# A change to a kernel

A Trainium2 kernel in raw Bass. Each change is traced through the code before it is run; then its result is given, and at the end why.

## The inputs

From the reference program:

~~~python
kernel_name = 'mk_gnn_preln_d4_gnn_r32_31e075'
~~~

The reference program's inputs, by name, type and shape:

~~~text
x: float32 [3125, 128]
src: int32 [50000]
dst: int32 [50000]
L0_gnn_W_lin: float32 [128, 128]
L0_gnn_W_agg: float32 [128, 128]
L1_gnn_W_l1: float32 [256, 128]
L1_gnn_b_l1: float32 [256]
L1_gnn_W_r1: float32 [256, 128]
L1_gnn_W_l2: float32 [256, 256]
L1_gnn_b_l2: float32 [256]
L1_gnn_W_r2: float32 [256, 256]
L1_gnn_res1_W: float32 [256, 128]
L1_gnn_res1_b: float32 [256]
L1_gnn_res2_W: float32 [256, 128]
L1_gnn_res2_b: float32 [256]
L1_gnn_fc1_W: float32 [256, 256]
L1_gnn_fc1_b: float32 [256]
L1_gnn_fc2_W: float32 [256, 256]
L1_gnn_fc2_b: float32 [256]
L1_gnn_fc3_W: float32 [128, 256]
L1_gnn_fc3_b: float32 [128]
L2_gnn_W_self: float32 [128, 128]
L2_gnn_b_self: float32 [128]
L2_gnn_W_nei: float32 [128, 128]
L2_gnn_b_nei: float32 [128]
L3_gnn_W: float32 [128, 128]
L3_gnn_W_self: float32 [128, 128]
L3_gnn_a_in: float32 [4, 64]
L3_gnn_a_out: float32 [4, 64]
L3_gnn_bias: float32 [128]
L3_gnn_ln_gamma: float32 [128]
L3_gnn_ln_beta: float32 [128]
~~~

## The kernel

This version passes the check below. Parts that the changes do not touch are left out, as marked.

~~~python
from contextlib import ExitStack
import numpy as np
import concourse.bass as bass
from concourse import mybir
F32 = mybir.dt.float32
F16 = mybir.dt.float16
BF16 = mybir.dt.bfloat16
I32 = mybir.dt.int32
ALU = mybir.AluOpType
ACT = mybir.ActivationFunctionType
AX_X = mybir.AxisListType.X
P = 128
N_NODES, N_EDGES, D = 3125, 50000, 128
TILES = -(-N_NODES // P)
NP_ = TILES * P
TAIL = N_NODES - (TILES - 1) * P
EP = 125
EC = N_EDGES // EP
GROUP = 8
# ... lines 20 to 23 left out
GROUPS = 2 * STEPS
LAP = 4
LAPS = GROUPS // LAP
AHEAD_OH, AHEAD_T = 3, 2
BLK = 400
NBLK = NP_ // BLK
HEADS, HD = 4, 32
H1 = 256
SC = 4 * HEADS
SPLIT = 3
# ... lines 34 to 37 left out
DEG_COL = NP_
C_ID, C_TRI, C_TRII, C_IOTA, C_ONE, C_MASK = 0, 128, 256, 384, 384 + CHUNKS, 384 + CHUNKS + 128
# ... lines 40 to 54 left out
def linker(eng, sem):
    count = [0]
    def link(ins):
        count[0] += 1
        ins.then_inc(sem, 1)
        eng.wait_ge(sem, count[0])
    return link
def gnn_kernel(nc, edges, x_in, consts, weights, bias_cols, bias_rows, attn, out, dbg=None):
    with ExitStack() as ctx:
        def sb(name, shape, dt=F32):
            return ctx.enter_context(nc.sbuf_tensor(name, shape, dt))
        def sem(name):
            return ctx.enter_context(nc.semaphore(name))
        def dram(name, shape):
            return nc.dram_tensor(name, shape, F32, kind="Internal").ap()
        PS = ctx.enter_context(nc.psum_tensor("PS", [P, 8 * BANK], F32))
        cst = sb("cst", [P, C_ALL])
        ident, tri, tri_incl = cst[:, C_ID:C_ID + P], cst[:, C_TRI:C_TRI + P], cst[:, C_TRII:C_TRII + P]
# ... lines 73 to 80 left out
        hT = sb("hT", [P, NP_])
        big = sb("big", [P, 16000])
        rdeg = sb("rdeg", [P, NP_])
# ... lines 84 to 88 left out
        OH = sb("OH", [P, SLOTS, P])
        G_flat = G[:, :, :].rearrange("p s f -> p (s f)")
        narrow = [G[:, s, 0:D] for s in range(SLOTS)]
        aggT = big[:, 12800:16000]
        scr = big[:, 12800:16000].rearrange("p (t f) -> p t f", t=TILES)
        h1T = big[:, 0:6400].rearrange("p (c n) -> p c n", c=2)
        agg2T = big[:, 6400:12800].rearrange("p (c n) -> p c n", c=2)
        h1N = agg2T[:, 0, :].rearrange("p (t f) -> p t f", t=TILES)
# ... lines 97 to 101 left out
        parts = sb("parts", [P, 2, TILES, SPLIT * HEADS])
# ... lines 103 to 107 left out
        comb = rdeg[:, :].rearrange("p (t f) -> p t f", t=TILES)
# ... lines 109 to 111 left out
        RING2 = LAP
        ring2 = big[:, 0:RING2 * GROUP * D].rearrange("p (b j f) -> p b j f", b=RING2, j=GROUP)
# ... lines 114 to 116 left out
        ex = big[:, 13312:14976].rearrange("p (h k) -> p h k", h=HEADS)
# ... lines 118 to 128 left out
        st = sb("st", [P, 8, TILES])
# ... lines 130 to 157 left out
        A = work[0:EP, 0:U * CHUNKS].bitcast(F16).rearrange("p (g j c) -> p g j c", g=2, j=U)
        B = work[0:EP, U * CHUNKS:U * (CHUNKS + P)].bitcast(F16).rearrange("p (g j c) -> p g j c", g=2, j=U)
        wide = [(G_flat if s < GROUP else work)[:, s % GROUP * H1:(s % GROUP + 1) * H1] for s in range(SLOTS)]
        blk = work[:, 0:8 * BLK].rearrange("p (x o c n) -> p x o c n", x=2, o=2, c=2)
        T = {n: dram(f"T_{n}", [NP_, w]) for n, w in (("h0", D), ("h1", D), ("g", H1), ("h2", D))}
        T_att = [dram(f"T_att{d}", [NP_, D + SPLIT * HEADS]) for d in range(2)]
        spill = [dram(f"spill{d}", [P, CHUNKS * D]) for d in range(2)]
        loaded_edges = sem("loaded_edges")
        loaded_consts = sem("loaded_consts")
        loaded_x = sem("loaded_x")
        loaded_w = sem("loaded_w")
        loaded_b = sem("loaded_b")
        dve_step = sem("dve_step")
        act_step = sem("act_step")
        pool_step = sem("pool_step")
        eq_ready = sem("eq_ready")
        payload_ready = sem("payload_ready")
        perm0_used = sem("perm0_used")
        placed = sem("placed")
        rstd_ready = sem("rstd_ready")
        zeros_ready = sem("zeros_ready")
        x_cleared = sem("x_cleared")
        counts_ready = sem("counts_ready")
        counts_summed = sem("counts_summed")
        chunks_ready = sem("chunks_ready")
        chunks_summed = sem("chunks_summed")
        bounds_ready = sem("bounds_ready")
        tiles_summed = sem("tiles_summed")
        where_ready = sem("where_ready")
        perm_used = sem("perm_used")
        perm_done = sem("perm_done")
        sorted_ready = sem("sorted_ready")
        table_ready = sem("table_ready")
        table_stored = sem("table_stored")
        idx_ready = sem("idx_ready")
        landed = [sem(f"landed{i}") for i in range(SLOTS)]
        oh_ready = sem("oh_ready")
        used = [sem(f"used{i}") for i in range(2)]
# ... lines 196 to 202 left out
        diag_ready = sem("diag_ready")
        rdeg_summed = sem("rdeg_summed")
        agg_ready = sem("agg_ready")
# ... lines 206 to 240 left out
        ex_ready = sem("ex_ready")
        scaled_ready = sem("scaled_ready")
# ... lines 243 to 245 left out
        dve_link = linker(nc.vector, dve_step)
# ... lines 247 to 251 left out
        def place_dve(v, d, pause):
# ... lines 253 to 258 left out
            dve_link(v.tensor_tensor(m3, iota[0:EP, 0:TILES].unsqueeze(2).to_broadcast([EP, TILES, EC]),
                                     tl.unsqueeze(1).to_broadcast([EP, TILES, EC]), ALU.is_equal))
# ... lines 261 to 263 left out
            end, n, before, first = (cnt[0:EP, i, :] for i in range(4))
# ... lines 265 to 284 left out
            dve_link(v.scalar_tensor_tensor(tile_sel[:, d, :], past, neg_mask[0:TILES, :], since, ALU.mult, ALU.add))
# ... lines 286 to 290 left out
            dve_link(v.tensor_scalar(first, first, float(P), -1.0, ALU.mult, ALU.add))
            dve_link(v.tensor_tensor(first, first, before, ALU.add))
            dve_link(v.tensor_tensor(s3, s3, first.unsqueeze(2).to_broadcast([EP, TILES, EC]), ALU.add))
            pause(3)
            dve_link(v.tensor_tensor(s3, s3, m3, ALU.mult))
# ... lines 296 to 304 left out
            dve_link(v.tensor_scalar(ev_i[:, 2, :], o_i, 256.0, 1.0, ALU.mult, ALU.add))
# ... lines 306 to 310 left out
        def where_group(v, n, g, at, k):
            v.wait_ge(perm_used, n + 1)
            for j in range(U):
                c = bass.ds(at + j, 1)
                v.tensor_scalar(A[:, g, j, :], iota_h[0:EP, :], sort_v[:, 0, c], None, ALU.is_equal)
                last = v.tensor_scalar(B[:, g, j, :], iota_h[0:EP, 0:P], sort_v[:, 1, c], sort_v[:, 2 + k, c],
                                       ALU.is_equal, ALU.mult)
# ... lines 318 to 326 left out
        def decode_dve(v, d, lo, hi):
            dve_link(v.scalar_tensor_tensor(cmp_i[:, 0, :], hi, 1024.0, lo, ALU.mult, ALU.add))
# ... lines 329 to 332 left out
        def permute_dve(v):
            def group(i, g, first=False):
                if not first:
                    v.wait_ge(perm0_used, 4 * i + g - 3)
                for j in range(U0):
                    c = bass.ds((4 * i + g) * U0 + j, 1)
# ... lines 339 to 341 left out
                    else:
                        for k in range(2):
                            last = v.tensor_scalar(B0[:, g, j, k, :], iota_h[0:EP, 0:P], sort_v[:, 1, c],
                                                   sort_v[:, 2 + k, c], ALU.is_equal, ALU.mult)
# ... lines 346 to 348 left out
            with v.Fori(1, LAPS0) as i:
# ... lines 350 to 354 left out
        def permute_act(a):
            with a.Fori(0, LAPS0) as i:
                for g in range(4):
                    a.wait_ge(eq_ready, 4 * i + g + 1)
                    for j in range(ACT_COLS):
                        for k in range(2):
                            c = bass.ds((4 * i + g) * U0 + j, 1)
                            last = a.activation(B0[:, g, j, k, :], eq0[:, g, j, :], ACT.Copy, scale=sort_v[:, 2 + k, c])
                    last.then_inc(payload_ready, 1)
        def permute_pe(t):
            for k in (4, 5):
                clear_bank(t, k)
            with t.Fori(0, LAPS0) as i:
# ... lines 368 to 390 left out
        def round_act(a, r, d, then=None):
            def step(i, half, first):
                if r or not first:
                    a.wait_ge(used[half], base(r) + i)
                c = bass.ds(i * SLOTS + half * GROUP, GROUP)
                a.copy(idxbuf[:, half, :], idx[:, d, c]).then_inc(idx_ready, 1)
# ... lines 397 to 400 left out
            with a.Fori(1, STEPS) as i:
                for half in range(2):
                    step(i, half, False)
        def round_pool(p, r, table, slots):
            def step(i):
                for half in range(2):
                    p.wait_ge(idx_ready, 2 * (base(r) + i) + half + 1)
                    p.sem_inc(gathers_begun)
                    for j in range(GROUP):
                        s = half * GROUP + j
                        p.indirect_dma_start(out=slots[s], out_offset=None, in_=table[:, :],
                                             in_offset=bass.IndirectOffsetOnAxis(ap=idxbuf[:, half, j:j + 1], axis=0)) \
                            .then_inc(landed[s], 16)
            with p.Fori(0, STEPS) as i:
                step(i)
        def one_hots(v, r, d, i, half, first=False):
            if r or not first:
                v.wait_ge(used[half], base(r) + i)
            c = bass.ds(i * SLOTS + half * GROUP, GROUP)
            v.tensor_tensor(OH[:, half * GROUP:(half + 1) * GROUP, :],
                            iota[:, 0:P].unsqueeze(1).to_broadcast([P, GROUP, P]),
                            key[:, d, c].unsqueeze(2).to_broadcast([P, GROUP, P]), ALU.is_equal).then_inc(oh_ready, 1)
        def round_dve(v, r, d, begin=1):
# ... lines 424 to 427 left out
            if r < 2:
                last = BEHIND[r] + PASS_GROUPS // STEP_GROUPS
                with v.Fori(BEHIND[r], last) as i:
# ... lines 431 to 436 left out
            if begin < STEPS:
                with v.Fori(begin, STEPS) as i:
# ... lines 439 to 457 left out
        def round_pe(t, r, d, degrees):
            clear_psum(t)
            def step(i, behind):
                for half in range(2):
                    tiles = load_tiles(t, d, bass.ds(i * SLOTS + half * GROUP, GROUP))
                    t.wait_ge(oh_ready, 2 * (base(r) + i) + half + 1)
                    for j in range(GROUP):
                        s = half * GROUP + j
                        t.wait_ge(landed[s], 16 * (base(r) + i + 1))
                        last = add_to(t, PS[:, bass.ds(tiles[j] * P, P)], G[:, s, 0:D], OH[:, s, :])
                        if degrees:
                            last = add_to(t, PS[:, bass.ds(tiles[j] + DEG_COL, 1)], OH[:, s, :], ones[:, 0:1])
# ... lines 470 to 475 left out
            if r == 0:
                with t.Fori(0, 2) as i:
# ... lines 478 to 480 left out
            if r < 2:
                with t.Fori(begin, BEHIND[r]) as i:
# ... lines 483 to 486 left out
                with t.Fori(BEHIND[r], begin) as i:
                    step(i, True)
            if begin < STEPS:
                with t.Fori(begin, STEPS) as i:
# ... lines 491 to 494 left out
        def wide_pe(t, r, d):
            clear_psum(t)
            with t.Fori(0, STEPS) as i:
                for half in range(2):
                    tiles = load_tiles(t, d, bass.ds(i * SLOTS + half * GROUP, GROUP))
                    t.wait_ge(oh_ready, 2 * (base(r) + i) + half + 1)
                    for q in range(2):
# ... lines 502 to 508 left out
                        for j in range(q * QUAD, (q + 1) * QUAD):
                            s = half * GROUP + j
                            last = add_to(t, PS[:, bass.ds(tiles[j] * P, P)], wide[s][:, 0:D], OH[:, s, :])
# ... lines 512 to 515 left out
        def wide_dve(v, r, d):
            acc = agg2T[:, 1, :]
            v.memset(acc, 0.0).then_inc(added, 1)
            def add(i, half):
                tiles = load_tiles(v, d, bass.ds(i * SLOTS + half * GROUP, GROUP))
                for q in range(2):
                    v.wait_ge(chunks_here, 4 * i + 2 * half + q + 1)
                    for j in range(q * QUAD, (q + 1) * QUAD):
                        v.wait_ge(added, i * SLOTS + half * GROUP + j + 1)
                        where = acc[:, bass.ds(tiles[j] * P, P)]
# ... lines 526 to 529 left out
            with v.Fori(0, STEPS - 1) as i:
# ... lines 531 to 536 left out
            dve_link(v.tensor_tensor(acc, acc, rdeg[:, :], ALU.mult))
        def bc(a, n):
            return a.unsqueeze(2).to_broadcast([P, a.shape[1], n])
        def norm_dve(v, n, relu):
            src = x if relu else h
            dve_link(v.tensor_reduce(st[:, 0, :], src[:, :, :], AX_X, ALU.add))
            dve_link(v.tensor_scalar(st[:, 0, :], st[:, 0, :], 1.0 / D, None, ALU.mult))
            dve_link(v.tensor_tensor(h[:, :, :], src[:, :, :], bc(st[:, 0, :], D), ALU.subtract))
            dve_link(v.tensor_tensor(scr, h[:, :, :], h[:, :, :], ALU.mult))
            v.tensor_reduce(st[:, 1, :], scr, AX_X, ALU.add).then_inc(var_ready, 1)
            v.wait_ge(std_ready, n + 1)
            dve_link(v.reciprocal(st[:, 3, :], st[:, 2, :]))
            if relu:
                v.scalar_tensor_tensor(h[:, :, :], h[:, :, :], 0.0, bc(st[:, 3, :], D), ALU.max, ALU.mult) \
                    .then_inc(h_ready, 1)
            else:
                dve_link(v.tensor_tensor(h[:, :, :], h[:, :, :], bc(st[:, 3, :], D), ALU.mult))
        def first_norm(p):
            halves = rdeg[:, :].rearrange("p (t f) -> p t f", t=TILES)
# ... lines 556 to 561 left out
            pool_link(fold(x, st[:, 0:1, :].rearrange("p a t -> p t a")))
            pool_link(p.tensor_scalar(st[:, 0, :], st[:, 0, :], 1.0 / D, None, ALU.mult))
            pool_link(p.tensor_tensor(h[:, :, :], x[:, :, :], bc(st[:, 0, :], D), ALU.subtract))
            pool_link(p.tensor_tensor(halves, h[:, :, :], h[:, :, :], ALU.mult))
            fold(halves, st[:, 1:2, :].rearrange("p a t -> p t a")).then_inc(var_ready, 1)
            p.wait_ge(rstd_ready, 1)
            pool_link(p.tensor_scalar(h[:, :, :], h[:, :, :], 0.0, None, ALU.max))
            p.tensor_tensor(h[:, :, :], h[:, :, :], bc(st[:, 3, :], D), ALU.mult).then_inc(h_ready, 1)
        def norm_act(a, n):
            a.wait_ge(var_ready, n + 1)
            a.activation(st[:, 2, :], st[:, 1, :], ACT.Sqrt, bias=eps[:, 0:1], scale=1.0 / D).then_inc(std_ready, 1)
        def transposes_pe(t, src_of, sem_):
            for k in range(TILES):
                last = t.transpose(PS[:, k * P:(k + 1) * P], src_of(k), ident)
            last.then_inc(sem_, 1)
        def node_major(t, pairs, sem_):
            for k in range(TILES):
                for n, (act_T, w) in enumerate(pairs):
                    last = t.matmul(PS[:, k * P:(k + 1) * P], act_T[:, k * P:(k + 1) * P], w,
                                    start=(n == 0), stop=(n == len(pairs) - 1))
            last.then_inc(sem_, 1)
        def wt(name, c=0, width=P):
            at = W_AT[name] + c
            return W[:, at:at + width]
        def agg_dve(v, r, dst, degrees, exact_one):
            v.wait_ge(round_done, r + 1)
            if degrees:
                n = degrees - 1
                deg = PS[:, DEG_COL:DEG_COL + TILES]
                if exact_one:
                    dve_link(v.tensor_scalar(st[:, 4, :], deg, 1.0, None, ALU.max))
                else:
                    dve_link(v.tensor_scalar(st[:, 4, :], deg, 1e-12, None, ALU.add))
                dve_link(v.reciprocal(st[:, 5, :], st[:, 4, :]))
                dve_link(v.tensor_copy(dst, PS[:, 0:NP_]))
                v.tensor_tensor(h[:, :, :], ident.unsqueeze(1).to_broadcast([P, TILES, P]), bc(st[:, 5, :], P),
                                ALU.mult).then_inc(diag_ready, 1)
                v.wait_ge(rdeg_summed, n + 1)
                dve_link(v.tensor_copy(rdeg[:, :], PS[:, 0:NP_]))
                v.tensor_tensor(dst, dst, rdeg[:, :], ALU.mult).then_inc(agg_ready, 1)
            else:
                v.tensor_tensor(dst, PS[:, 0:NP_], rdeg[:, :], ALU.mult).then_inc(agg_ready, 1)
        def rdeg_pe(t, n):
            t.wait_ge(diag_ready, n)
            hf = h[:, :, :].rearrange("p t f -> p (t f)")
            for a0 in range(0, NP_, BANK):
                a1 = min(a0 + BANK, NP_)
                last = t.matmul(PS[:, a0:a1], ones, hf[:, a0:a1], start=True, stop=True)
            last.then_inc(rdeg_summed, 1)
        def ps2(bank):
            return PS[:, bank * BANK:(bank + 2) * BANK].rearrange("p (c n) -> p c n", c=2)[:, :, 0:BLK]
        def lin_pe(t, bank, terms, sem_=None):
            for ob in range(2):
                o = PS[:, (bank + ob) * BANK:(bank + ob) * BANK + BLK]
                for n, (name, c, rhs) in enumerate(terms):
                    last = t.matmul(o, wt(name, c * H1 + ob * P), rhs, start=(n == 0), stop=(n == len(terms) - 1))
            if sem_ is not None:
                last.then_inc(sem_, 1)
        def elu_act(a, n, X, bname):
            a.wait_ge(lin_ready, n)
            for ob in range(2):
                last = a.activation(blk[:, X, 0, ob, :], PS[:, (2 * X + ob) * BANK:(2 * X + ob) * BANK + BLK], ACT.Exp,
                                    bias=bcol[:, BCOL[bname] + ob:BCOL[bname] + ob + 1])
# ... lines 625 to 645 left out
        def cols(i, X):
            return bass.ds(i * (2 * BLK) + X * BLK, BLK)
        def sage1_pe(t):
            with t.Fori(0, PAIRS) as i:
                for X in range(2):
                    t.wait_ge(act_done, 2 * i + 1 + X)
                    lin_pe(t, 2 * X, [("l1", 0, aggT[:, cols(i, X)]), ("r1", 0, hT[:, cols(i, X)])], lin_ready)
        def chain_pe(t):
            with t.Fori(0, PAIRS) as i:
                for X in range(2):
# ... lines 656 to 658 left out
                    lin_pe(t, 2 * X, [("l2", k, agg2T[:, k, c]) for k in range(2)]
# ... lines 660 to 667 left out
        def sage1_act(a):
            with a.Fori(0, PAIRS) as i:
                for X in range(2):
                    elu_act(a, 2 * i + 1 + X, X, "b_l1")
        def chain_act(a):
            with a.Fori(0, PAIRS) as i:
# ... lines 674 to 676 left out
        def sage1_dve(v):
            with v.Fori(0, PAIRS) as i:
                for X in range(2):
                    elu_dve(v, 2 * i + 1 + X, X, "b_l1", h1T[:, :, cols(i, X)])
        def chain_dve(v):
            with v.Fori(0, PAIRS) as i:
# ... lines 683 to 686 left out
                for X in range(2):
                    elu_dve(v, 8 + 6 * i + 4 + X + 1, X, "fc2", agg2T[:, :, cols(i, X)], ("res2", 4 * i + 2 + X + 1))
        def top_act(a, r, d):
            def indices(i, half, spills=None):
                c = bass.ds(i * SLOTS + half * GROUP, GROUP)
                a.wait_ge(used[half], base(r) + i)
                if spills is not None:
                    a.wait_ge(spilled[half], spills)
                a.copy(idxbuf[:, half, :], idx[:, d, c]).then_inc(idx_ready, 1)
            def step(i, more):
                for half in range(2):
                    a.wait_ge(sT_summed, 2 * (STEPS * d + i) + half + 1)
                    c = bass.ds(i * SLOTS + half * GROUP, GROUP)
                    a.copy(sE[0][:, c, :], G[:, half * GROUP:(half + 1) * GROUP, D:])
                    at = (4 + 2 * half) * BANK
                    a.copy(sT[0:SPLIT * HEADS, half * GROUP:(half + 1) * GROUP, :],
                           PS[0:SPLIT * HEADS, at:at + GROUP * P].rearrange("p (j e) -> p j e", j=GROUP)) \
                        .then_inc(sT_ready, 1)
                    if more:
                        indices(i + 1, half, 16 * (STEPS * d + i + 1))
            for half in range(2):
                indices(0, half)
            with a.Fori(0, STEPS - 1) as i:
                step(i, True)
            step(STEPS - 1, False)
        def late_top_act(a, r, d):
            def bring(i, half):
                n = 2 * i + half
                a.wait_ge(scores_here, n + 1)
                a.wait_ge(sT_summed, 2 * STEPS * d + n - 1)
                a.copy(score_buf[:, half, :, :], sE[d][:, bass.ds(i * SLOTS + half * GROUP, GROUP), :]) \
                    .then_inc(scores_brought, 1)
            def take(i, half):
                a.wait_ge(sT_summed, 2 * (STEPS * d + i) + half + 1)
                bank = PS[0:SPLIT * HEADS, (4 + 2 * half) * BANK:(5 + 2 * half) * BANK].bitcast(BF16)
                a.copy(sT[0:SPLIT * HEADS, half * GROUP:(half + 1) * GROUP, :],
                       bank.rearrange("p (j e) -> p j e", j=GROUP)).then_inc(sT_ready, 1)
            bring(0, 0)
            with a.Fori(0, STEPS - 1) as i:
                bring(i, 1)
                take(i, 0)
# ... lines 728 to 732 left out
        def top_pe(t, r, d):
            def turn(i, half):
# ... lines 735 to 738 left out
                for j in range(GROUP):
                    s = half * GROUP + j
                    if d == 0:
                        t.wait_ge(landed[s], 16 * (base(r) + i + 1))
                        last = t.transpose(PS[0:SPLIT * HEADS, at + j * P:at + (j + 1) * P], G[:, s, D:], ident)
# ... lines 744 to 746 left out
            def mask(i, half):
# ... lines 748 to 750 left out
                for j in range(GROUP):
# ... lines 752 to 754 left out
                    t.matmul(PS[:, bank:bank + BANK], OHb[:, s, :],
                             big_id[:, :].unsqueeze(1).to_broadcast([P, HEADS, P]), start=True, stop=False,
# ... lines 757 to 762 left out
            if d == 0:
                with t.Fori(0, STEPS) as i:
# ... lines 765 to 767 left out
            else:
                turn(0, 0)
                with t.Fori(0, STEPS - 1) as i:
# ... lines 771 to 780 left out
        def top_dve(v, r, d):
            def others(i, half):
                v.wait_ge(used[half], base(r) + i)
                c = bass.ds(i * SLOTS + half * GROUP, GROUP)
                v.tensor_tensor(OHb[:, half * GROUP:(half + 1) * GROUP, :],
                                iota[:, 0:P].unsqueeze(1).to_broadcast([P, GROUP, P]),
                                key[:, d, c].unsqueeze(2).to_broadcast([P, GROUP, P]), ALU.not_equal) \
                    .then_inc(oh_ready, 1)
            def reduce(i, half, chunks):
                for j in chunks:
                    v.wait_ge(masked_ready, (2 * (STEPS * d + i) + half) * GROUP + j + 1)
                    bank = (j % 4) * BANK
                    v.tensor_reduce(cmax[:, :, bass.ds(i * SLOTS + half * GROUP + j, 1)].rearrange("p h k -> p (h k)"),
                                    PS[:, bank:bank + BANK].rearrange("p (h e) -> p h e", h=HEADS), AX_X, ALU.max) \
                        .then_inc(reduced, 1)
            first, second = range(0, GROUP // 2), range(GROUP // 2, GROUP)
            others(0, 0)
            with v.Fori(0, STEPS - 1) as i:
                for half in range(2):
                    reduce(i, half, first)
                    others(i + half, 1 - half)
                    reduce(i, half, second)
            reduce(STEPS - 1, 0, first)
# ... lines 804 to 808 left out
        def guard_dve(v, d):
# ... lines 810 to 814 left out
            dve_link(v.tensor_scalar(reset, reset, NEG_BIG, None, ALU.mult))
# ... lines 816 to 825 left out
            v.scalar_tensor_tensor(mr[:, 0:HEADS, :], mr[:, 0:HEADS, :], 0.2, mr[:, 0:HEADS, :], ALU.mult, ALU.max) \
# ... lines 827 to 837 left out
            def one_hot(i, b):
                n = n0 + LAP * i + b
                v.wait_ge(turned, n + 1)
                c = bass.ds((i * LAP + b) * GROUP, GROUP)
                v.tensor_tensor(eq[:, b % LAP, :, :], iota[:, 0:P].unsqueeze(1).to_broadcast([P, GROUP, P]),
                                key[:, d, c].unsqueeze(2).to_broadcast([P, GROUP, P]), ALU.is_equal) \
                    .then_inc(oh_again, 1)
            def take(i, b):
                n = n0 + LAP * i + b
                v.wait_ge(er_summed, LAP + n + 1)
                c = bass.ds((i * LAP + b) * GROUP, GROUP)
# ... lines 849 to 854 left out
            with v.Fori(0, LAPS - 1) as i:
# ... lines 856 to 858 left out
            for b in range(LAP):
                if b + AHEAD_OH < LAP:
                    one_hot(LAPS - 1, b + AHEAD_OH)
                take(LAPS - 1, b)
            v.wait_ge(er_ready, 2 + GROUPS * (d + 1))
            dve_link(v.tensor_tensor(ex, sender, er[:, HEADS:, :], ALU.add))
            dve_link(v.scalar_tensor_tensor(ex, ex, 0.2, ex, ALU.mult, ALU.max))
            dve_link(v.tensor_tensor(ex, ex, er[:, 0:HEADS, :], ALU.subtract))
            v.tensor_scalar(ex, ex, 0.0, None, ALU.min).then_inc(arg_ready, 1)
        def guard_pe(t, d):
# ... lines 869 to 883 left out
            def take(i, b):
# ... lines 885 to 887 left out
                for j in range(GROUP):
                    at = (4 + b % 2) * BANK + 24 * j
                    k = bass.ds((i * LAP + b) * GROUP + j, 1)
# ... lines 891 to 895 left out
            with t.Fori(0, LAPS - 1) as i:
# ... lines 897 to 899 left out
            for b in range(LAP):
                if b + AHEAD_T < LAP:
                    turn(LAPS - 1, b + AHEAD_T)
                take(LAPS - 1, b)
        def guard_act(a, d):
            for half in range(2):
                a.wait_ge(spilled[half], 16 * STEPS)
            with a.Fori(0, LAPS) as i:
                for b in range(LAP):
# ... lines 909 to 912 left out
                    a.copy(ohT[:, b, :, :], bank.rearrange("p (j e) -> p j e", j=GROUP)).then_inc(ohT_ready, 1)
            a.wait_ge(arg_ready, d + 1)
            a.activation(ex, ex, ACT.Exp).then_inc(ex_ready, 1)
        def spill_sp(sp, r, d):
            with sp.Fori(0, STEPS) as i:
                for half in range(2):
                    for j in range(GROUP):
                        sp.wait_ge(landed[half * GROUP + j], 16 * (base(r) + i + 1))
                    c = bass.ds((i * SLOTS + half * GROUP) * D, GROUP * D)
# ... lines 922 to 925 left out
        def ahead_pool(p, r, d):
            p.wait_ge(self_summed, 1)
            def gather(i, b, first=False):
                if not first:
                    p.wait_ge(spilled1[b], 16 * i)
                c = bass.ds((i * RING1 + b) * GROUP, GROUP)
# ... lines 932 to 934 left out
                for j in range(GROUP):
                    p.indirect_dma_start(out=ring1[:, b, j, :], out_offset=None, in_=T_att[d][:, :],
                                         in_offset=bass.IndirectOffsetOnAxis(ap=idxbuf1[:, b, j:j + 1], axis=0)) \
                        .then_inc(landed1[b], 16)
            def send(i, b):
                p.wait_ge(landed1[b], 16 * GROUP * (i + 1))
                g = i * RING1 + b
                p.tensor_copy(sE[d][:, bass.ds(g * GROUP, GROUP), :], ring1[:, b, :, D:]).then_inc(scores_here, 1)
                p.wait_ge(scores_here, g + 1)
                p.sem_inc(spills_begun)
                p.dma_start(spill[d][:, bass.ds(g * (GROUP * D), GROUP * D)].rearrange("p (j f) -> p j f", j=GROUP),
# ... lines 946 to 952 left out
            with p.Fori(1, turns) as i:
                for b in range(RING1):
                    gather(i, b)
                    send(i if b else i - 1, (b - 1) % RING1)
            gather(turns, 0)
            send(turns - 1, RING1 - 1)
            send(turns, 0)
            for b in range(RING1):
                p.wait_ge(spilled1[b], 16 * (turns + (b < odd)))
        def back_sp(sp, d):
            if d == 1:
                for b in range(RING1):
                    sp.wait_ge(spilled1[b], 16 * (GROUPS // RING1 + (b < GROUPS % RING1)))
            sp.wait_ge(ex_ready, d + 1)
            with sp.Fori(0, LAPS) as i:
                for b in range(RING2):
                    sp.wait_ge(weighed, 2 * STEPS * d + RING2 * i + b + 1)
# ... lines 970 to 975 stand in the diff
            for k in range(SPLIT):
                dve_link(v.tensor_copy(exb[:, k, :, :], rest))
                if k < SPLIT - 1:
                    dve_link(v.tensor_tensor(ex_rest, rest, exb[:, k, :, :], ALU.subtract))
                    rest = ex_rest
            v.nop().then_inc(exb_ready, 1)
            with v.Fori(0, LAPS) as i:
                for b in range(RING2):
                    half = b % 2
                    n = 2 * STEPS * d + RING2 * i + b
                    v.wait_ge(weighed, n + RING2 - 1)
                    c = bass.ds((i * RING2 + b) * GROUP, GROUP)
                    v.tensor_tensor(OH[:, half * GROUP:(half + 1) * GROUP, :],
# ... lines 989 to 998 stand in the diff
                    a.wait_ge(oh_third, GROUPS * d + RING2 * i + b + 1)
                    half = b % 2
                    c = bass.ds((i * RING2 + b) * GROUP, GROUP)
                    a.copy(exs[:, half, :, :].rearrange("p j (s h) -> p s h j", s=SPLIT), exb[:, :, :, c])
                    a.copy(OHw[:, half, :, :], OH[:, half * GROUP:(half + 1) * GROUP, :]).then_inc(oh_cast, 1)
        def weighted_pe(t, d):
            clear_psum(t)
            with t.Fori(0, LAPS) as i:
                for b in range(RING2):
                    c = bass.ds((i * RING2 + b) * GROUP, GROUP)
                    tiles = load_tiles(t, d, c)
                    n = GROUPS * d + RING2 * i + b
                    t.wait_ge(scaled_ready, n + 1)
                    for j in range(GROUP):
                        s = (b % 2) * GROUP + j
                        add_to(t, PS[:, bass.ds(tiles[j] * P, P)], OH[:, s, :], ring2[:, b, j, :])
                    t.wait_ge(oh_cast, n + 1)
                    for j in range(GROUP):
                        at = bass.ds(tiles[j] * (SPLIT * HEADS) + DEG_COL, SPLIT * HEADS)
                        last = add_to(t, PS[:, at], OHw[:, b % 2, j, :], exs[:, b % 2, j, :])
                    last.then_inc(weighed, 1)
            t.wait_ge(weighed, RING2 + 2 * STEPS * (d + 1))
            t.drain().then_inc(weighted_done, 1)
        def weighted_out_dve(v, d):
# ... lines 1023 to 1025 left out
            dve_link(v.tensor_reduce(den.rearrange("p (t h) -> p t h", h=HEADS), PS[:, DEG_COL:DEG_COL + SPLIT * n]
                                     .rearrange("p (t s h) -> p t h s", s=SPLIT, h=HEADS), AX_X, ALU.add))
            dve_link(v.tensor_scalar(den, den, 1e-8, None, ALU.add))
            dve_link(v.reciprocal(rden[:, 1, :], den))
            hv = h[:, :, :].rearrange("p t (h f) -> p (t h) f", h=HEADS)
            dve_link(v.tensor_tensor(hv, PS[:, 0:NP_].rearrange("p (n f) -> p n f", f=HD),
                                     rden[:, 1, :].unsqueeze(2).to_broadcast([P, n, HD]), ALU.mult))
            dve_link(v.tensor_tensor(comb, comb, h[:, :, :], ALU.add))
            v.nop().then_inc(den_ready, 1)
        elu_done = sem("elu_done")
        mrb_ready = sem("mrb_ready")
        oh_third = sem("oh_third")
        weighed = sem("weighed")
        scores_here = sem("scores_here")
        scores_brought = sem("scores_brought")
        landed1 = [sem(f"landed1_{b}") for b in range(RING1)]
        spilled1 = [sem(f"spilled1_{b}") for b in range(RING1)]
        idx_copied = sem("idx_copied")
        spills_begun = sem("spills_begun")
        exb_ready = sem("exb_ready")
        oh_cast = sem("oh_cast")
        weighted_done = sem("weighted_done")
        spilled = [sem(f"spilled{i}") for i in range(2)]
        back = [sem(f"back{i}") for i in range(RING2)]
        ident_b = sb("ident_b", [P, P], BF16)
        table = {n: sem(f"table_{n}") for n in ("h0", "h1", "g", "h2", "att")}
        chunks_here = sem("chunks_here")
        added = sem("added")
        clipped = sem("clipped")
        rden = sb("rden", [P, 2, TILES * HEADS])
        rowsum = sb("rowsum", [P, D])
        def table_rows(name):
            return T[name].rearrange("(t p) f -> p t f", p=P)
        @block.sync
        def _(sp):
            sp.dma_start(e_i[:, :, :], edges.rearrange("k (p j) -> p k j", p=EP)).then_inc(loaded_edges, 16)
            sp.dma_start(cst[:, :], consts).then_inc(loaded_consts, 16)
            sp.wait_ge(x_cleared, 1)
            with sp.Fori(0, TILES - 1) as i:
                sp.dma_start(x[:, bass.ds(i, 1), :].rearrange("p t f -> p (t f)"), x_in[bass.ds(i * P, P), :]) \
                    .then_inc(loaded_x, 16)
            sp.dma_start(x[0:TAIL, TILES - 1, :], x_in[(TILES - 1) * P:N_NODES, :]).then_inc(loaded_x, 16)
            sp.dma_start(W[:, :], weights).then_inc(loaded_w, 16)
            sp.dma_start(bcol[:, :], bias_cols).then_inc(loaded_b, 16)
            sp.dma_start(brow[:, :, :], bias_rows.unsqueeze(0).to_broadcast([P, ROWS, D])).then_inc(loaded_b, 16)
            sp.dma_start(attn_sb[:, :], attn).then_inc(loaded_b, 16)
            sp.wait_ge(h_ready, 1)
            sp.dma_start(table_rows("h0"), h[:, :, :]).then_inc(table["h0"], 16)
            sp.wait_ge(h_ready, 2)
            sp.dma_start(table_rows("h1"), h[:, :, :]).then_inc(table["h1"], 16)
            sp.wait_ge(h1_ready, 1)
            sp.dma_start(table_rows("g")[:, :, 0:D], h[:, :, :]).then_inc(table["g"], 16)
            sp.wait_ge(h1_ready, 2)
            sp.dma_start(table_rows("g")[:, :, D:], h1N).then_inc(table["g"], 16)
            sp.wait_ge(h_ready, 3)
            sp.dma_start(table_rows("h2"), h[:, :, :]).then_inc(table["h2"], 16)
            sp.wait_ge(proj_ready, 1)
            sp.wait_ge(parts_ready, 1)
            for d in range(2):
                rows = T_att[d].rearrange("(t p) f -> p t f", p=P)
                sp.dma_start(rows[:, :, 0:D], h[:, :, :]).then_inc(table["att"], 16)
                sp.dma_start(rows[:, :, D:], parts[:, d, :, :]).then_inc(table["att"], 16)
            spill_sp(sp, 4, 0)
            for d in range(2):
                back_sp(sp, d)
            sp.wait_ge(x_final, 1)
            sp.dma_start(out[0:(TILES - 1) * P, :].rearrange("(t p) f -> p t f", p=P), x[:, 0:TILES - 1, :]) \
                .then_inc(stored, 16)
            sp.dma_start(out[(TILES - 1) * P:N_NODES, :], x[0:TAIL, TILES - 1, :]).then_inc(stored, 16)
            sp.wait_ge(stored, 32)
        @block.gpsimd
        def _(p):
            p.memset(x[:, TILES - 1, :], 0.0).then_inc(x_cleared, 1)
            p.memset(zeros[:, :], 0.0)
            p.memset(sT[:, :, :], 0.0)
            p.memset(eps[:, :], 1e-5).then_inc(zeros_ready, 1)
            p.wait_ge(loaded_x, 16 * TILES)
            first_norm(p)
            for r, name in enumerate(("h0", "h1", "g", "h2")):
                p.wait_ge(table[name], 32 if name == "g" else 16)
                round_pool(p, r, T[name], wide if name == "g" else narrow)
# ... lines 1107 to 1112 stand in the diff
            v.wait_ge(loaded_edges, 16)
            v.wait_ge(loaded_consts, 16)
            dve_link(v.tensor_copy(iota_h[:, :], iota))
            dve_link(v.tensor_copy(ident_b[:, :], ident))
            dve_link(v.tensor_scalar(big_id[:, :], ident, NEG_BIG, None, ALU.mult))
            dve_link(v.tensor_copy(pick[:, :, :], cst[:, C_PICK:C_ALL].rearrange("p (h m) -> p h m", h=HEADS)))
            def invert(k):
                if k == 5:
                    v.wait_ge(std_ready, 1)
                    v.reciprocal(st[:, 3, :], st[:, 2, :]).then_inc(rstd_ready, 1)
            place_dve(v, 0, invert)
            v.nop().then_inc(placed, 1)
            permute_dve(v)
            v.wait_ge(sorted_ready, 1)
            v.wait_ge(loaded_b, 48)
            dve_link(v.tensor_scalar(bcol_m1[:, :], bcol[:, :], -1.0, None, ALU.add))
            dve_link(v.tensor_tensor(rowsum[:, :], brow[:, ROW["L2_self"], :], brow[:, ROW["L2_nei"], :], ALU.add))
            def row(a):
                return a.unsqueeze(1).to_broadcast([P, TILES, D])
            ps3 = PS[:, 0:NP_].rearrange("p (t f) -> p t f", t=TILES)
            for half in range(2):
                one_hots(v, 0, 0, 0, half, True)
            def between(k):
                for half in range(2):
                    one_hots(v, 0, 0, k, half)
            place_dve(v, 1, between)
            round_dve(v, 0, 0, BEHIND[0])
            agg_dve(v, 0, aggT, 1, True)
            v.wait_ge(square_ready, 1)
            dve_link(v.tensor_reduce(st[:, 6, :], h[:, :, :], AX_X, ALU.add))
            v.nop().then_inc(sumsq_ready, 1)
            v.wait_ge(len_ready, 1)
            dve_link(v.tensor_scalar(st[:, 7, :], st[:, 7, :], 1e-12, None, ALU.max))
            dve_link(v.reciprocal(st[:, 6, :], st[:, 7, :]))
            dve_link(v.tensor_tensor(h[:, :, :], ps3, bc(st[:, 6, :], D), ALU.mult))
            dve_link(v.tensor_tensor(x[:, :, :], x[:, :, :], h[:, :, :], ALU.add))
            norm_dve(v, 1, True)
            v.wait_ge(hT_ready, 2)
            round_dve(v, 1, 0)
            agg_dve(v, 1, aggT, 0, True)
            v.sem_inc(act_done, 2)
            sage1_dve(v)
            v.wait_ge(h1_ready, 2)
            wide_dve(v, 2, 0)
            agg_dve(v, 2, agg2T[:, 0, :], 0, True)
            chain_dve(v)
            v.wait_ge(fc3_summed, 1)
            v.tensor_tensor(h[:, :, :], ps3, row(brow[:, ROW["fc3"], :]), ALU.add).then_inc(z_ready, 1)
            v.wait_ge(log_ready, 1)
            dve_link(v.scalar_tensor_tensor(h[:, :, :], h[:, :, :], 0.0, scr, ALU.max, ALU.add))
            dve_link(v.tensor_tensor(x[:, :, :], x[:, :, :], h[:, :, :], ALU.add))
            norm_dve(v, 2, True)
            v.wait_ge(hT_ready, 3)
            round_dve(v, 3, 1)
            agg_dve(v, 3, aggT, 2, False)
            v.wait_ge(out2_summed, 1)
            dve_link(v.tensor_tensor(h[:, :, :], ps3, row(rowsum[:, :]), ALU.add))
            dve_link(v.scalar_tensor_tensor(x[:, :, :], h[:, :, :], 0.0, x[:, :, :], ALU.max, ALU.add))
            norm_dve(v, 3, True)
            v.wait_ge(hT_ready, 4)
            v.wait_ge(score_summed, 1)
            dve_link(v.tensor_copy(score[:, :, :], PS[:, 7 * BANK:7 * BANK + TILES * SC]
                                   .rearrange("p (t c) -> p t c", t=TILES)))
            for d in range(2):
# ... lines 1177 to 1179 left out
                for k in range(SPLIT):
                    part = parts[:, d, :, k * HEADS:(k + 1) * HEADS]
# ... lines 1182 to 1205 left out
            dve_link(v.tensor_tensor(h[:, :, :], h[:, :, :], row(brow[:, ROW["gamma"], :]), ALU.mult))
# ... lines 1207 to 1209 left out
        def _(t):
# ... lines 1211 to 1228 left out
            t.wait_ge(agg_ready, 1)
            node_major(t, [(hT, wt("L0_lin")), (aggT, wt("L0_agg"))], out0_summed)
# ... lines 1231 to 1234 left out
            t.wait_ge(agg_ready, 2)
# ... lines 1236 to 1243 left out
            t.wait_ge(agg_ready, 3)
            chain_pe(t)
            t.wait_ge(act_done, 10 + 6 * PAIRS)
            node_major(t, [(agg2T[:, 0, :], wt("fc3", 0)), (agg2T[:, 1, :], wt("fc3", D))], fc3_summed)
# ... lines 1248 to 1253 left out
            t.wait_ge(agg_ready, 4)
            node_major(t, [(hT, wt("L2_self")), (aggT, wt("L2_nei"))], out2_summed)
# ... lines 1256 to 1267 left out
            for d in range(2):
                for hd in range(HEADS):
                    at = (d * HEADS + hd) * P
                    last = t.transpose(PS[0:TILES, at:at + P], score[:, :, 8 * d + HEADS + hd], ident)
# ... lines 1272 to 1275 left out
            t.sem_inc(weighed, RING2)
            for d in range(2):
                top_pe(t, 4 + d, d)
                guard_pe(t, d)
                t.wait_ge(exb_ready, d + 1)
                weighted_pe(t, d)
                t.wait_ge(den_ready, d + 1)
        @block.scalar
        def _(a):
            def copy_hT(n):
                a.wait_ge(hT_summed, n)
                a.copy(hT[:, :], PS[:, 0:NP_]).then_inc(hT_ready, 1)
            a.wait_ge(wx_summed, 1)
            a.copy(Wx[:, :], PS[:, 7 * BANK:7 * BANK + SC]).then_inc(wx_ready, 1)
            norm_act(a, 0)
            a.wait_ge(placed, 1)
            permute_act(a)
            a.wait_ge(sorted_ready, 1)
            round_act(a, 0, 0, lambda: copy_hT(1))
            a.wait_ge(out0_summed, 1)
            a.activation(h[:, :, :], PS[:, 0:NP_].rearrange("p (t f) -> p t f", t=TILES), ACT.Square) \
                .then_inc(square_ready, 1)
            a.wait_ge(sumsq_ready, 1)
            a.activation(st[:, 7, :], st[:, 6, :], ACT.Sqrt).then_inc(len_ready, 1)
            norm_act(a, 1)
            copy_hT(2)
            round_act(a, 1, 0)
            sage1_act(a)
            for k in range(2):
                a.wait_ge(h1_transposed, k + 1)
                a.copy(h[:, :, :] if k == 0 else h1N, PS[:, 0:NP_].rearrange("p (t f) -> p t f", t=TILES)) \
                    .then_inc(h1_ready, 1)
            round_act(a, 2, 0)
            chain_act(a)
            a.wait_ge(z_ready, 1)
            act_link(a.activation(scr, h[:, :, :], ACT.Abs))
            act_link(a.activation(scr, scr, ACT.Exp, scale=-1.0))
            a.activation(scr, scr, ACT.Ln, bias=1.0).then_inc(log_ready, 1)
            norm_act(a, 2)
            copy_hT(3)
            a.wait_ge(sorted_ready, 2)
            round_act(a, 3, 1)
            norm_act(a, 3)
            copy_hT(4)
            a.wait_ge(rT_ready, 1)
            a.sem_inc(ohT_ready, LAP)
            for d in range(2):
                (late_top_act if d else top_act)(a, 4 + d, d)
                guard_act(a, d)
                weighted_act(a, d)
            norm_act(a, 4)
def pack_consts():
    c = np.zeros((P, C_ALL), np.float32)
    c[:, C_ID:C_ID + P] = np.eye(P)
    c[:, C_TRI:C_TRI + P] = np.triu(np.ones((P, P)), 1)
    c[:, C_TRII:C_TRII + P] = np.triu(np.ones((P, P)), 0)
    c[:, C_IOTA:C_IOTA + CHUNKS] = np.arange(CHUNKS)
    c[:, C_ONE:C_ONE + P] = 1.0
    c[:TILES - 1, C_MASK] = -1.0
    for part in range(SPLIT):
        for hd in range(HEADS):
# ... lines 1337 to 1355 left out
def pack_attn(g):
    c = np.zeros((P, SC), np.float32)
    for d, name in enumerate(("L3_gnn_a_in", "L3_gnn_a_out")):
        for role in range(2):
            for hd in range(HEADS):
                c[hd * HD:(hd + 1) * HD, d * 8 + role * HEADS + hd] = g(name)[hd, role * HD:(role + 1) * HD]
    return c
def kernel(**inp):
# ... lines 1364 to 1368 left out
    rows = ["L1_gnn_fc3_b", "L2_gnn_b_self", "L2_gnn_b_nei", "L3_gnn_bias", "L3_gnn_ln_gamma", "L3_gnn_ln_beta"]
    arrays = {"edges": np.stack([g("src"), g("dst")]), "x_in": g("x"), "consts": pack_consts(),
              "weights": pack_weights(g), "bias_cols": pack_bias_cols(g), "bias_rows": np.stack([g(n) for n in rows]),
# ... lines 1372 to 1378 left out
~~~

## The check

Each version is built for the chip and then run in the instruction-level simulator with its race detector on. The run must end, and the outputs must be finite and agree with the reference within bounds. A version can fail by a data race, a semaphore race, a deadlock, NaN or inf, wrong values, a read of memory that it has not written, or a refusal by the build. The simulator fills memory that was never written with NaN and refuses most reads of bytes that still belong to an earlier tile. The race detector takes semaphore waits and drains, with what follows from them, as order. Queue order serves between TensorE's matmuls and transposes, except in the row-tile case below; on another engine it does not order a compute instruction's write after an earlier compute instruction's read, whatever the distance. It also counts as data races, when nothing orders them, two engines on one PSUM bank and 32-partition quadrant, reads included; two matmuls from different row tiles of one tiling mode into one bank and quadrant; and two Pool instructions in which different Q7 cores both read or both write the same 16 partitions, the cores being counted from each operand's start partition. A wait on an engine's compute instruction covers its earlier compute instructions. Most reads of SBUF or PSUM bytes last written under another tensor's name are refused, padding included.

## Change 1, to the kernel above

~~~diff
--- before.py
+++ after.py
@@ -970,6 +970,17 @@
                     c = bass.ds((i * RING2 + b) * (GROUP * D), GROUP * D)
                     sp.dma_start(ring2[:, b, :, :].rearrange("p j f -> p (j f)"), spill[d][:, c]) \
                         .then_inc(back[b], 16)
+        def scale_rows(eng, i, b, d):
+            eng.wait_ge(back[b], 16 * (LAPS * d + i + 1))
+            c = bass.ds((i * RING2 + b) * GROUP, GROUP)
+            g = ring2[:, b, :, :].rearrange("p j (h f) -> p j h f", h=HEADS)
+            eng.tensor_tensor(g, g, ex[:, :, c].rearrange("p h k -> p k h").unsqueeze(3)
+                              .to_broadcast([P, GROUP, HEADS, HD]), ALU.mult).then_inc(scaled_ready, 1)
+        def scale_pool(p, d):
+            p.wait_ge(ex_ready, d + 1)
+            with p.Fori(0, LAPS) as i:
+                for b in range(RING2):
+                    scale_rows(p, i, b, d)
         def weighted_dve(v, d):
             v.wait_ge(ex_ready, d + 1)
             rest = ex
@@ -989,10 +1000,8 @@
                                     iota[:, 0:P].unsqueeze(1).to_broadcast([P, GROUP, P]),
                                     key[:, d, c].unsqueeze(2).to_broadcast([P, GROUP, P]), ALU.is_equal) \
                         .then_inc(oh_third, 1)
-                    v.wait_ge(back[b], 16 * (LAPS * d + i + 1))
-                    g = ring2[:, b, :, :].rearrange("p j (h f) -> p j h f", h=HEADS)
-                    v.tensor_tensor(g, g, ex[:, :, c].rearrange("p h k -> p k h").unsqueeze(3)
-                                    .to_broadcast([P, GROUP, HEADS, HD]), ALU.mult).then_inc(scaled_ready, 1)
+                    if d == 0:
+                        scale_rows(v, i, b, d)
         def weighted_act(a, d):
             with a.Fori(0, LAPS) as i:
                 for b in range(RING2):
@@ -1107,6 +1116,7 @@
             p.wait_ge(table["att"], 64)
             round_pool(p, 4, T_att[0], [G[:, s, :] for s in range(SLOTS)])
             ahead_pool(p, 5, 1)
+            scale_pool(p, 1)
         @block.vector
         def _(v):
             v.wait_ge(zeros_ready, 1)
~~~

### Trace

1. The hunks in order.
 - Hunk 1 adds `scale_rows(eng, i, b, d)`, which waits `back[b]`, multiplies `ring2[:, b]` in place by `ex[:, :, c]` and increments `scaled_ready`. It also adds `scale_pool(p, d)`, which waits `ex_ready` at d + 1 and loops LAPS × RING2.
 - Hunk 2 replaces the inline scaling in `weighted_dve` with `if d == 0: scale_rows(v, ...)`. For d = 1 the Vector engine no longer waits `back[b]`, touches `ring2` or increments `scaled_ready` there.
 - Hunk 3 calls `scale_pool(p, 1)` on the Pool queue after `ahead_pool(p, 5, 1)`.
 - No shape, allocation or PSUM bank changes.

2. Constants. `ex = big[:, 13312:14976]` has 1664 columns over HEADS = 4, so CHUNKS is 416. With GROUP = 8 that gives 52 groups, consistent with GROUPS = 2 * STEPS, STEPS = 26 and LAPS = 13. RING2 is 4. For d = 1, n = 52 + 4i + b, running 52..103.

3. Pass d = 0. `if d == 0` is a Python test, so the same four lines are emitted on the Vector engine in the same place, after the one-hot. The wait `back[b] >= 16 * (i + 1)`, the operands and the increment are unchanged. The first pass is as before.

4. Legality of the new Pool instruction. `g` is `ring2[:, b]` viewed as p, j, h, f, that is 128 × 8 × 4 × 32. `ex` is a view of `big` with the last dimension broadcast. Both are F32 in SBUF with 128 partitions from dim 0, and nothing lies in PSUM. Pool already runs `tensor_tensor` with a broadcast operand in `first_norm`. Each core works on its own 16 partitions, so no two cores meet. It closes.

5. Does Pool read `ring2` and `ex` after they are written? `back_sp` loads `ring2[:, b]` with `.then_inc(back[b], 16)`. The Pool wait is 16 * (13 + i + 1): 224 for i = 0, 320 for i = 6, 416 for i = 12. These are the full counts after 13 loads in d = 0. The next load into slot b waits for `weighed` of the group that last used it, so no two loads on `back[b]` are in flight together. `ex` is finished by `a.activation(ex, ex, ACT.Exp).then_inc(ex_ready, 1)`, and `p.wait_ge(ex_ready, d + 1)` waits for 2. During d = 1 the Vector engine only reads `ex` after that. Both reads are ordered.

6. Can `scaled_ready` be met by mixed increments? The Vector engine makes 52 increments in d = 0 and Pool makes 52 in d = 1. Pool passes `ex_ready >= 2` only after the scalar engine waited `arg_ready >= 2`. The Vector engine increments that in its second guard, after its whole d = 0 loop, and a wait on an engine's compute instruction covers its earlier compute instructions. The increments therefore form two ordered runs, and PE's `n + 1` reaches 53..104. No semaphore race shows here.

7. Could Pool block the chain? `ahead_pool` ends with waits on `spilled1`, and `back_sp` for d = 1 waits for those same counts. Pool next needs `ex_ready` at 2, which comes from the guard. The scores the guard needs are sent inside `ahead_pool`, before its end. PE advances `weighed`, SP refills, Pool scales, PE multiplies. PE starts with `t.sem_inc(weighed, RING2)`, so the first four loads can go. No cycle appears in the printed lines.

8. What did the removed Vector increment also cover? In `weighted_pe`:
 `t.wait_ge(scaled_ready, n + 1)` followed by `add_to(t, PS[...], OH[:, s, :], ring2[:, b, j, :])`.
 This matmul reads two operands: `ring2`, and the one-hot `OH`, which `weighted_dve` writes with `.then_inc(oh_third, 1)`. PE has no printed wait on `oh_third` here. Before the change the scaling followed the one-hot on the same Vector queue, so waiting for `scaled_ready` also covered the write of `OH`. Does another wait now cover it for d = 1?

9. First trip of d = 1, i = 0, b = 0, n = 52. PE has passed `exb_ready >= 2`, which the Vector engine increments on a `nop` before its loop and so before this one-hot. PE then waits `scaled_ready >= 53`, now from Pool. Pool's chain is `ex_ready >= 2` and `back[0] >= 224`; SP's is `ex_ready >= 2` and `weighed >= 53`, already held at 56. None of these follows the Vector write of `OH[:, 0:8, :]`. The wait `t.wait_ge(oh_cast, n + 1)`, which goes through `oh_third` on the scalar engine, would cover it, but it stands after the eight matmuls that read `OH`.

10. Middle trip, i = 6, b = 1, n = 77. The Vector engine waits `weighed >= 80`. With the initial 4 that means groups up to 75 are finished, which orders its write to `OH[:, 8:16, :]` after the old readers. PE has waited `oh_cast >= 77` in group 76, which covers one-hots up to n = 76 only. Its wait for group 77 is `scaled_ready >= 78` from Pool, and Pool may have scaled `ring2[:, 1]` already. The write for n = 77 and the read for n = 77 stay unordered.

11. Last trip, i = 12, b = 3, n = 103. The same holds: `oh_cast >= 103` covers n = 102, and `scaled_ready >= 104` is Pool's. Every group of d = 1 therefore has an unordered write and read of `OH`. `load_tiles` and `add_to` are left out; their uses in `round_pe` and `wide_pe` sit beside explicit `oh_ready` waits, so nothing printed suggests that they wait for the one-hot.

12. Remaining places. The scalar engine's `OHw` copy waits `oh_third`, so it is ordered. The next refill of `ring2` waits `weighed`, which follows PE's read and so Pool's write. The final division follows `weighted_done`, after all Pool scalings PE waited for. No second fault appears.

13. Weighing. The only gap is TensorE reading `OH` in the second weighted pass under a semaphore that Pool raises, while the Vector engine writes `OH`. It is missing on every schedule as an ordering. Actual timing might often give right values, or stale one-hots and wrong sums, but the race detector looks for order. The forecast is a data race on `OH` in SBUF, at the first group of d = 1.

Verdict before the run: it fails with a data race (chance of passing: 4 in 100).

### Result

The version failed with a data race.

~~~text
RaceCondition: Single-core race (core 0)
READ(OH) without proper synchronization with prior op WRITE(OH) which is DVE instruction #4738, but this READ is only synchronized with DVE instructions through #4737.
Prior Instruction I-4236 : DVE TensorTensor out=[dt.float32@OH_set:[[2048, 128], [1, 1024]]] in=[dt.float32@cst_set+384:[[1441, 128], [0, 8], [1, 128]], dt.float32@key_set:R[DVE_tmp_4243][[832, 128], [1, 8], [0, 128]]] op=AluOpType.is_equal  update:S[oh_third]++1
Current Instruction I-9256 :  PE Matmult out=[dt.float32@PS_set:R[PE_tmp_9254][[4096, 128], [1, 128]]] in=[dt.float32@big_set:[[16000, 128], [1, 128]], dt.float32@OH_set:[[2048, 128], [1, 128]]] start_tensor_calc=False stop_tensor_calc=True tile_size=(128, 128) tile_position=(0, 0) 
~~~

## Trying a fix

Steps 8 and 9 found this. I-4236 is the Vector `is_equal` into `OH`, DVE #4738; I-9256 is the matmul reading `OH` and `ring2`, ordered only through #4737. PE needs the Vector one-hot count before those matmuls; a direct `oh_third` wait supplies it and leaves scaling on Pool.

~~~diff
--- before.py
+++ after.py
@@ -1018,4 +1018,5 @@
                     tiles = load_tiles(t, d, c)
                     n = GROUPS * d + RING2 * i + b
+                    t.wait_ge(oh_third, n + 1)
                     t.wait_ge(scaled_ready, n + 1)
                     for j in range(GROUP):
~~~

`oh_third` rises once per group, so n + 1 runs 1..104 and covers the one-hot each matmul reads. The Vector engine raises it after waiting `weighed` at n + 3, met by groups through n - 2, so no cycle forms. Later increments follow the counted ones on the Vector engine, as for the scalar engine's wait. Reuse of `OH` and `ring2` stays behind `weighed`. What remains is a hidden fault in Pool's scaling or a left-out line. Chance of passing: 88 in 100.

The patched version passed the check.

The pass confirms that a PE wait on `oh_third` closes the race and that no second fault that the check can find was hidden behind it; the patched version was not run on a chip. The patch cures the fault and keeps the second pass's scaling on Pool. For d = 0 the wait adds no order, since `scaled_ready` there still comes from the Vector engine after the one-hot. It gives up no overlap that was safe.

## Why change 1 failed

The Trainium skill, in "Trainium Architecture — The Big Picture", gives the deciding rule: engines run in parallel and synchronize only through semaphores. Before the change `t.wait_ge(scaled_ready, n + 1)` protected the `OH` read, because the Vector engine raised it after writing the one-hot. A chip could be harmed too: PE may multiply by the previous or a half-written one-hot, giving wrong sums (not run).

The trace in hindsight. The forecast before the first run was right. Step 8 decided it by asking what else the removed Vector increment had covered, and step 9 followed n = 52 to the gap. The message settles the doubt about `add_to` in step 11: whatever its left-out body does, it does not order this read. Steps 6 and 12 leaned on the left-out Vector sequence, for the second guard's place and the final division; the patched version keeps Pool's scaling and passed, which agrees with both.

To carry over. When work that raises a semaphore moves to another engine, list each buffer the waiter reads and check that each one's writer is still covered by some wait before the read, since the old increment also vouched for earlier instructions on its queue.
